# A change to a kernel

A Trainium2 kernel in raw Bass. Each change is traced through the code before it is run; then its result is given, and at the end why.

## The inputs

From the reference program:

~~~python
kernel_name = 'mk_gps_d1_gnn_r8_2c2545'
~~~

The reference program's inputs, by name, type and shape:

~~~text
x: float32 [6250, 256]
src: int32 [106250]
dst: int32 [106250]
L0_gnn_W0_0: float32 [256, 512]
L0_gnn_b0_0: float32 [512]
L0_gnn_W1_0: float32 [256, 512]
L0_gnn_b1_0: float32 [512]
L0_gnn_W0_1: float32 [512, 256]
L0_gnn_b0_1: float32 [256]
L0_gnn_W1_1: float32 [512, 256]
L0_gnn_b1_1: float32 [256]
L0_mix_Wq: float32 [256, 256]
L0_mix_bq: float32 [256]
L0_mix_Wk: float32 [256, 256]
L0_mix_bk: float32 [256]
L0_mix_Wv: float32 [256, 256]
L0_mix_bv: float32 [256]
L0_mix_Wfc: float32 [256, 256]
L0_mix_bfc: float32 [256]
L0_ffn_Wg: float32 [256, 8]
L0_ffn_bg: float32 [8]
L0_ffn_bias: float32 [8]
L0_ffn_W1: float32 [8, 256, 512]
L0_ffn_b1: float32 [8, 512]
L0_ffn_W2: float32 [8, 512, 256]
L0_ffn_b2: float32 [8, 256]
~~~

## The kernel

This version passes the check below. Parts that the changes do not touch are left out, as marked.

~~~python
import concourse.bass as bass
from concourse import mybir
from contextlib import ExitStack
F32, F16, I32 = mybir.dt.float32, mybir.dt.float16, mybir.dt.int32
U32, BF16 = mybir.dt.uint32, mybir.dt.bfloat16
ALU, ACT, AX = mybir.AluOpType, mybir.ActivationFunctionType, mybir.AxisListType
RADD = bass.bass_isa.ReduceOp.add
P = 128
N, D, F, EXPERTS, HEADS = 6250, 256, 512, 8, 8
EDGES = 106250
T = -(-N // P)
LAST = N - (T - 1) * P
E = 832
LASTE = EDGES - (P - 1) * E
STEP = 16
NS = E // STEP
CAP = 20
WIN = P * CAP
U = T + 1
PACK = 7
RB = 10
DA, DB, DJ = 8, 16, 13
ABLK = T + 1
STORE = ((0, 5), (5, 9), (9, 13))
TC = T + 3
QB = 4
Q = TC // QB
LEAD = 3
S = 2048.0
W = 7
HALF = ((0, 4), (4, 3))
OVROW = T * P
BLK = 256
NBLK = (2 * N + EXPERTS * (BLK - 1)) // BLK
REG = -(-(N + BLK) // BLK) * BLK
SPARE_ROW = EXPERTS * REG
ROWS = SPARE_ROW + BLK
RING = 6
CNT = 300
EPS = 1e-5
def gps_layer(nc, io):
    ctx = ExitStack()
    with ctx:
        ctx.enter_context(nc.allow_non_contiguous_dma(reason="bias columns"))
        def sb(name, shape, dt=F32):
            return ctx.enter_context(nc.sbuf_tensor(name, shape, dt))
        def sem(name):
            return ctx.enter_context(nc.semaphore(name))
        feat_dram = nc.dram_tensor("feat_dram", [(T + 1) * P, 2 * D], F16).ap()
        sum_dram = nc.dram_tensor("sum_dram", [(T + 2) * P, 2 * D], F32).ap()
        a_dram = nc.dram_tensor("a_dram", [T, P, ABLK * P], F16).ap()
        ends_dram = nc.dram_tensor("ends_dram", [2, P, E], I32).ap()
        w_dram = nc.dram_tensor("w_dram", [EXPERTS, P, 8 * F], F16).ap()
        rows_dram = nc.dram_tensor("rows_dram", [ROWS, 2 * D], F16).ap()
        y_dram = nc.dram_tensor("y_dram", [NBLK * BLK, D], F32).ap()
        xT_dram = nc.dram_tensor("xT_dram", [T * P, D], F32).ap()
        RW = sb("RW", [P, 2 * 8 * F + T * 2 * D], F16)
# ... lines 58 to 61 left out
        class Words:
            def __init__(self):
                self.at = 0
            def i32(self, n):
                self.at += n
                assert self.at <= T * D, self.at
                return R3i[:, self.at - n:self.at]
            def f32(self, n):
                self.at += n
                assert self.at <= T * D, self.at
                return R3[:, self.at - n:self.at]
            def f16(self, n):
                n = -(-n // 2)
                self.at += n
                assert self.at <= T * D, self.at
                return R3h[:, 2 * (self.at - n):2 * self.at]
        wr = Words()
        NK, NG = PACK * CAP, T // PACK
        eD = wr.i32(E)
        wS, wD = wr.i32(T * CAP), wr.i32(T * CAP)
        uI, tI, sI, dI = (wr.i32(NK) for _ in range(4))
        uF, tF, badF, ownF, movF = (wr.f32(NK) for _ in range(5))
        key1 = wr.f16(T * CAP)
        key2, val2, low2k = (wr.f16(T * CAP * 2).rearrange("p (c k) -> p c k", k=2) for _ in range(3))
        within = wr.f32(T * CAP)
        at_pairs = wr.at
        same = wr.f16(PACK * CAP * CAP)
        ahead = wr.f16(PACK * CAP * CAP)
        wr.at = at_pairs
        below = wr.f16(T * NS)
        sampI = wr.i32(NS)
        sampF = wr.f16(NS)
        cntS = wr.f16(U)
        cntF = wr.f32(T)
        wr.at = at_pairs
        cover = wr.f16(T * TC)
        wr.at = 0
        digitI = wr.i32((T + 1) * TC)
        TT = sb("TT", [P, (T + 1) * TC], F16)
        TU = sb("TU", [P, (T + 1) * TC], F16)
        iotaR = sb("iotaR", [P, P], F16)
        iotaU = sb("iotaU", [P, U], F16)
        tiles = sb("tiles", [P, T])
        back = sb("back", [P, T])
        half = sb("half", [P, 1])
        earlier = sb("earlier", [P, CAP * CAP], F16)
# ... lines 108 to 158 left out
        BIG = 17330
# ... lines 160 to 162 left out
        def BB(q):
            return q % 4 if q < 12 else 4
        def blocks(q):
            return QB if q < Q - 1 else 2
        def Y4(i):
            return 4 + (i % 3 if i < 6 else 3)
        banks = [ctx.enter_context(nc.psum_tensor(f"bank{i}", [P, 512], F32)) for i in range(8)]
        bank0h = banks[0][:, :].bitcast(F16)
        class Space:
            def __init__(self, at=0):
                self.at = at
            def f32(self, *shape):
                n = 1
                for s in shape:
                    n *= s
                ap = big[:, self.at:self.at + n]
                self.at += n
                assert self.at <= BIG, self.at
                return ap
            def f16(self, *shape):
                n = 1
                for s in shape:
                    n *= s
                ap = bigh[:, 2 * self.at:2 * self.at + n]
                self.at += -(-n // 2)
                assert self.at <= BIG, self.at
                return ap
            def i32(self, *shape):
                n = 1
                for s in shape:
                    n *= s
                ap = bigi[:, self.at:self.at + n]
                self.at += n
                assert self.at <= BIG, self.at
                return ap
        sp1 = Space()
        OH = [sp1.f16(CAP * U) for _ in range(2)]
        at_L = sp1.at
        V = [sp1.f16(CAP * 2 * U) for _ in range(3)]
        R1 = [sp1.f16(CAP * P) for _ in range(2)]
        at_T = at_L + 4 * 2 * D
        sqs = big[:, at_T:at_T + 1024]
        base = [sp1.f16(U) for _ in range(2)]
        prod = sp1.f16(CAP * U)
        held = sp1.f32(CAP)
        rank2 = sp1.f16(CAP * 2).rearrange("p (c k) -> p c k", k=2)
        A12 = sp1.f16(2 * T * U).rearrange("p (k n) -> p k n", k=2)
        xs = sp1.f32(D + 1)
        xlo = sp1.f32(D)
        Gs = sp1.f32(2 * (D + 1)).rearrange("p (k n) -> p k n", k=2)
        Wq, Wk, Wv, Wfc = (sp1.f32(2 * D).rearrange("p (k n) -> p k n", k=2) for _ in range(4))
        hmask = sp1.f32(2 * D).rearrange("p (k n) -> p k n", k=2)
        xin = [sp1.f32(D) for _ in range(2)]
        xst = [sp1.f32(D) for _ in range(2)]
        sp2 = Space(at_L)
        WkT, WvT, B1s, PTs = (sp2.f32(2 * D).rearrange("p (k n) -> p k n", k=2) for _ in range(4))
        assert sp2.at <= at_T
        sp2 = Space(at_T + 1024)
        WfT, Rs = (sp2.f32(2 * D).rearrange("p (k n) -> p k n", k=2) for _ in range(2))
        bqc = sp1.f32(2)
        rows = sp1.f32(9 * D).rearrange("p (r n) -> p r n", r=9)
        BK, BV, BFC, B01, B11, SV, SK, ZB, SPARE = range(9)
        sp3b = Space()
        OT = [sp3b.f16(P * QB).rearrange("p (b m) -> p b m", b=QB) for _ in range(Q)]
        OU = [sp3b.f16(P * QB).rearrange("p (b m) -> p b m", b=QB) for _ in range(Q)]
        at_ab = 2 * sp3b.at
        Ab = [sp3b.f16(QB * P) for _ in range(Q)]
        AB = [bigh[:, i * ABLK * P:(i + 1) * ABLK * P] for i in range(2)]
# ... lines 231 to 241 left out
        seen = sp3b.f16(8)
# ... lines 243 to 270 left out
        Z, Y = spz.f16(14 * DB), spz.f16(P)
# ... lines 272 to 306 left out
        TOP = BIG - (4 * T * 2 + 2 * NBLK + 8 + 8 + 8 * 8 + NBLK + 8 * 5 + 24 + 8 + 2 * P // 2 + 16)
# ... lines 308 to 322 left out
        for s in (sp3b, spo, sp5, sp6):
            assert s.at <= TOP, (s.at, TOP)
        for s in (sp1, sp4):
            assert s.at <= lasting, (s.at, lasting)
        assert spo.at + EXPERTS * D <= TOP, (spo.at, TOP)
        bankh = [b[:, :].bitcast(F16) for b in banks]
        def w1(e, part, k, f):
            return RW[:, bass.ds(e * (8 * F) + (part * 2 * F + k * F + f * P), P)]
        def w2(e, part, f):
            return RW[:, bass.ds(e * (8 * F) + ((2 + part) * 2 * F + f * D), D)]
# ... lines 333 to 339 left out
        s_oh = sem("s_oh")
        s_val = sem("s_val")
        s_before = sem("s_before")
        s_base = sem("s_base")
# ... lines 344 to 463 left out
            def stretch(t):
                g = t // PACK
                if t % PACK == 0 and g >= 3:
                    sp.wait_ge(s_window[g % 3], (g // 3) * 2 * PACK * 16)
                r = sp.value_load(winI[0:1, t:t + 1], min_val=0, max_val=EDGES - WIN)
                for end, arr in (("src", wS), ("dst", wD)):
                    sp.dma_start(arr[:, t * CAP:(t + 1) * CAP],
                                 io[end][bass.ds(r, WIN)].rearrange("(p c) -> p c", c=CAP))\
                      .then_inc(s_window[g % 3], 16)
# ... lines 473 to 510 left out
            def load4(g, par):
                rows4 = xT_dram[g * (W * P):(g + 1) * (W * P), :] if isinstance(g, int) else \
                    xT_dram[bass.ds(g * (W * P), W * P), :]
                sp.dma_start(xT4[par].rearrange("p (t c) -> p t c", t=W),
                             rows4.rearrange("(t p) c -> p t c", p=P)).then_inc(s_x4[par], 16)
# ... lines 516 to 532 left out
            def load_a(t, par, free=None):
                if free is not None:
                    sp.wait_ge(s_ap[1], free)
                for h, (n0, n1) in enumerate(((0, 6 * QB * P), (6 * QB * P, ABLK * P))):
                    rows_a = a_dram[t, :, n0:n1] if isinstance(t, int) else \
                        a_dram[bass.ds(t, 1), :, n0:n1].rearrange("a p c -> (a p) c")
                    sp.dma_start(AB[par][:, n0:n1], rows_a).then_inc(s_A[par][h], 16)
# ... lines 540 to 548 left out
            def rows_x(t):
                sp.wait_ge(s_xrf, t + 1)
                sp.dma_start(xres, io["x"][bass.ds(t * P, P), :]).then_inc(s_xr, 16)
# ... lines 552 to 568 left out
            def load5(b, par):
                sp.wait_ge(s_tx, b + 1)
                r = sp.value_load(rowI[0:1, bass.ds(b, 1)], min_val=0, max_val=SPARE_ROW)
                sp.dma_start(xb5[par].rearrange("p j n -> p (j n)"),
                             rows_dram[bass.ds(r, BLK), :].rearrange("(p j) c -> p (j c)", j=2))\
                  .then_inc(s_xb[par], 16)
            def store5(b, par):
                sp.wait_ge(s_da, b + 3)
                sp.dma_start(y_dram[bass.ds(b * BLK, BLK), :].rearrange("(p j) c -> p (j c)", j=2), y5[par])\
                  .then_inc(s_yst[par], 16)
# ... lines 579 to 595 left out
        def _(pool):
            allow = dict(allow_small_or_imprecise_dtypes=True)
            nc.gpsimd.iota(zrow[:, :], [[0, 1]], base=OVROW, channel_multiplier=1, **allow)
            nc.gpsimd.iota(iotaR[:, :], [[1, P]], base=0, channel_multiplier=0, **allow)
            nc.gpsimd.iota(iotaU[:, :], [[1, U]], base=0, channel_multiplier=0, **allow)
            nc.gpsimd.iota(tiles[:, :], [[1, T]], base=0, channel_multiplier=0, **allow)
            nc.gpsimd.iota(back[:, :], [[-1, T]], base=T, channel_multiplier=0, **allow)
            nc.gpsimd.iota(digitA[:, :], [[DB, DA]], base=0, channel_multiplier=0, **allow)
            nc.gpsimd.iota(digitB[:, :], [[1, DB]], base=0, channel_multiplier=0, **allow)
            nc.gpsimd.iota(lane[:, :], [[0, 1]], base=0, channel_multiplier=1)
            nc.gpsimd.memset(samej[:, :], 1.0)
            nc.gpsimd.memset(ones16, 1.0)
            nc.gpsimd.memset(earlier[:, :], 1.0)
            nc.gpsimd.memset(flip[:, :], 0.0)
            nc.gpsimd.memset(lower, 1.0)
            nc.gpsimd.memset(pads[:, :], OVROW)
            pool.drain()
            nc.gpsimd.affine_select(out=lower, in_=lower, compare_op=ALU.is_ge, fill=0.0,
                                    base=-1, pattern=[[1, P]], channel_multiplier=-1)
            sj = samej[:, :].rearrange("p (j b) -> p j b", b=DB)
            nc.gpsimd.affine_select(out=sj, in_=sj, compare_op=ALU.is_ge, fill=0.0, base=0,
                                    pattern=[[-DA, DJ], [0, DB]], channel_multiplier=1)
            pool.drain()
            nc.gpsimd.affine_select(out=sj, in_=sj, compare_op=ALU.is_ge, fill=0.0, base=DA - 1,
                                    pattern=[[DA, DJ], [0, DB]], channel_multiplier=-1)
# ... lines 621 to 656 left out
            def wait(s, n):
                pool.drain()
                pool.wait_ge(s, n)
                nc.gpsimd.tensor_tensor(pwait[:, 0:1], ones[:, 0:1], ones[:, 0:1], ALU.add)
# ... lines 661 to 728 left out
            def weights(e):
                if e:
                    pool.wait_ge(s_we, 16 * e)
                pool.dma_start(RW[:, e * 8 * F:(e + 1) * 8 * F], w_dram[e, :, :]).then_inc(s_we, 16)
# ... lines 733 to 735 left out
            def scatter(t, par, rows=P):
                wait(s_slot2, t + 1)
                for k in range(2):
                    pool.indirect_dma_start(
                        out=rows_dram, out_offset=bass.IndirectOffsetOnAxis(ap=slot2[par][0:rows, k:k + 1], axis=0),
                        in_=xrow[par][0:rows, :], in_offset=None).then_inc(s_sx[par], 16)
# ... lines 742 to 760 left out
        def _(dve):
# ... lines 762 to 779 left out
            def wide(ap, shape):
                return ap.rearrange("p (a n) -> p a n", a=1).to_broadcast(shape)
            def deep(ap, shape):
                return ap.rearrange("p (n a) -> p n a", a=1).to_broadcast(shape)
            def twice(ap, n, m):
                return ap.rearrange("p n (a k) -> p n a k", a=1).to_broadcast([P, n, m, 2])
            def inturn(ap, n, m):
                return ap.rearrange("p (a m k) -> p a m k", a=1, k=2).to_broadcast([P, n, m, 2])
            dve.wait_ge(s_edges, 48)
# ... lines 789 to 794 left out
            bv = below.rearrange("p (t n) -> p t n", t=T)
            v.tensor_tensor(bv, deep(tiles[:, :], [P, T, NS]), wide(sampF, [P, T, NS]), ALU.is_gt)
            dve.drain()
            v.tensor_reduce(cntF, bv, AX.X, ALU.add)
            dve.drain()
            v.tensor_copy(cntS[:, 0:T], cntF).then_inc(s_start, 1)
# ... lines 801 to 815 left out
            dve.drain()
            v.tensor_scalar(winI[:, :], winF[:, :], 0.0, float(EDGES - WIN), ALU.max, ALU.min).then_inc(s_start, 1)
            def prepare(g):
                sl = slice(g * NK, (g + 1) * NK)
                dve.wait_ge(s_window[g % 3], (g // 3 + 1) * 2 * PACK * 16)
                v.tensor_scalar(uI, wS[:, sl], 7, None, ALU.logical_shift_right)
                v.tensor_scalar(tI, wD[:, sl], 7, None, ALU.logical_shift_right)
                v.tensor_scalar(sI, wS[:, sl], P - 1, None, ALU.bitwise_and)
                v.tensor_scalar(dI, wD[:, sl], P - 1, None, ALU.bitwise_and)
                dve.drain()
                v.tensor_copy(uF, uI)
                v.tensor_copy(tF, tI)
                v.tensor_scalar(val2[:, sl, :], deep(sI, [P, NK, 2]), 1.0, None, ALU.add)
                v.tensor_scalar(low2k[:, sl, :], deep(dI, [P, NK, 2]), 1.0, None, ALU.add)
                dve.drain()
                def tile(ap):
                    return ap.rearrange("p (t c) -> p t c", c=CAP)
                mine = deep(tiles[:, g * PACK:(g + 1) * PACK], [P, PACK, CAP])
                v.tensor_tensor(tile(badF), tile(tF), mine, ALU.not_equal)
                v.tensor_tensor(tile(ownF), tile(uF), mine, ALU.is_equal)
                dve.drain()
                v.scalar_tensor_tensor(out=tile(movF), in0=tile(ownF), scalar=half[:, 0:1],
                                       in1=deep(back[:, g * PACK:(g + 1) * PACK], [P, PACK, CAP]),
                                       op0=ALU.mult, op1=ALU.mult)
                v.scalar_tensor_tensor(out=tF, in0=badF, scalar=64.0, in1=uF, op0=ALU.mult, op1=ALU.add)
                dve.drain()
                v.tensor_tensor(key1[:, sl], tF, movF, ALU.add)
                v.tensor_tensor(key2[:, sl, :], deep(tF, [P, NK, 2]), deep(movF, [P, NK, 2]), ALU.add)
                dve.drain()
                for i in range(PACK):
                    ks = slice(g * NK + i * CAP, g * NK + (i + 1) * CAP)
                    v.tensor_tensor(same[:, i * CAP * CAP:(i + 1) * CAP * CAP].rearrange("p (a m k) -> p a m k", a=CAP, k=2),
                                    inturn(key1[:, ks], CAP, CAP // 2), twice(key2[:, ks, :], CAP, CAP // 2), ALU.is_equal)
                dve.drain()
                v.tensor_tensor(ahead.rearrange("p (i n) -> p i n", i=PACK),
                                same.rearrange("p (i n) -> p i n", i=PACK),
                                wide(earlier[:, :], [P, PACK, CAP * CAP]), ALU.mult)
                dve.drain()
                v.tensor_reduce(within[:, sl], ahead.rearrange("p (c n) -> p c n", n=CAP), AX.X, ALU.add)
                dve.drain()
            def onehots(t, par):
                sl = slice(t * CAP, (t + 1) * CAP)
                oh = OH[par].rearrange("p (c m k) -> p c m k", c=CAP, k=2)
                if t >= 2:
                    dve.wait_ge(s_before, t - 1)
                v.tensor_tensor(oh, inturn(iotaU[:, :], CAP, U // 2), twice(key2[:, sl, :], CAP, U // 2),
                                ALU.is_equal).then_inc(s_oh, 1)
                dve.drain()
                if t >= 3:
                    dve.wait_ge(s_filed, t - 2)
                vv = V[t % 3].rearrange("p (c j m k) -> p c j m k", c=CAP, j=2, k=2)
                v.tensor_tensor(vv[:, :, 0, :, :], oh, twice(low2k[:, sl, :], CAP, U // 2), ALU.mult)
                v.tensor_tensor(vv[:, :, 1, :, :], oh, twice(val2[:, sl, :], CAP, U // 2), ALU.mult).then_inc(s_val, 1)
            def ranks(t, par):
                sl = slice(t * CAP, (t + 1) * CAP)
                dve.wait_ge(s_base, t + 1)
                v.tensor_tensor(prod.rearrange("p (c u) -> p c u", u=U), OH[par].rearrange("p (c u) -> p c u", u=U),
                                wide(base[par], [P, CAP, U]), ALU.mult)
                dve.drain()
                v.tensor_reduce(held, prod.rearrange("p (c u) -> p c u", u=U), AX.X, ALU.add)
                dve.drain()
                v.tensor_tensor(rank2, deep(held, [P, CAP, 2]), deep(within[:, sl], [P, CAP, 2]), ALU.add)
                dve.drain()
                if t >= 2:
                    dve.wait_ge(s_filed, t - 1)
                v.tensor_tensor(R1[par].rearrange("p (c m k) -> p c m k", c=CAP, k=2),
                                inturn(iotaR[:, :], CAP, P // 2), twice(rank2, CAP, P // 2),
                                ALU.is_equal).then_inc(s_rank, 1)
            def variance(t):
                dve.wait_ge(s_x[t % 2], 16 * (t // 2) + 16)
                v.bn_stats(stats[:, :], xin[t % 2])
                dve.drain()
                v.bn_aggr(mv[:, :], stats[:, :]).then_inc(s_stat, 1)
            def normal(t):
                dve.wait_ge(s_std, t + 1)
                v.reciprocal(rstd[:, :], rstd[:, :])
                dve.drain()
                dve.wait_ge(s_xt, t + 1)
                v.tensor_scalar(xs[:, 0:D], xin[t % 2], mv[:, 0:1], rstd[:, 0:1],
                                ALU.subtract, ALU.mult).then_inc(s_xn, 1)
            def low(t):
                dve.wait_ge(s_xhi, t + 1)
                dve.wait_ge(s_xlo, t + 1)
                v.scalar_tensor_tensor(out=xlo, in0=xs[:, 0:D], scalar=S, in1=R2[:, bass.ds(t * 2 * D, D)],
                                       op0=ALU.mult, op1=ALU.subtract).then_inc(s_xl, 1)
# ... lines 901 to 912 left out
            tv, uv = (x[:, 0:T * TC].rearrange("p (t u) -> p t u", u=TC) for x in (TT, TU))
            dst, src = (A12[:, i, :].rearrange("p (t u) -> p t u", u=U) for i in range(2))
            for i, (tab, own) in enumerate(((tv, dst), (uv, src))):
                for b in range(T // RB + 1):
# ... lines 917 to 921 left out
            dve.drain()
            hd, ld = (A12[:, i, 0:(T - 1) * U + T:U + 1] for i in range(2))
            v.tensor_copy(TT[:, 0:T * TC:TC + 1], hd)
            v.tensor_copy(TU[:, 0:T * TC:TC + 1], ld)
# ... lines 926 to 936 left out
            dve.drain()
            v.tensor_reduce(small[:, 56:57], cover, AX.X, ALU.add).then_inc(s_flag, 1)
            dve.wait_ge(s_fp, 2)
            v.tensor_scalar(fit[:, :], banks[4][:, 0:1], float(2 * EDGES), None, ALU.is_equal)
# ... lines 941 to 948 left out
            def copied(ins):
                ins.then_inc(s_vm, 1)
            def k2(ap):
                return ap.rearrange("p (k n) -> p k n", k=2)
# ... lines 953 to 1006 left out
            def pairs(n, q, col):
                if q == 0:
                    dve.drain()
                    for kd, tab in zip(keys, (TT, TU)):
                        v.tensor_scalar(kd[:, :, :], deep(tab[:, bass.ds(col, TC)], [P, TC, 2]), 1.0, None, ALU.mult)
                    dve.drain()
                dve.wait_ge(s_bl, n + 1)
                for out, kd in ((OT, keys[0]), (OU, keys[1])):
                    last = v.tensor_tensor(out[q].rearrange("p b (m k) -> p b m k", k=2),
                                           inturn(iotaB[:, :], QB, P // 2), twice(kd[:, q * QB:(q + 1) * QB, :], QB, P // 2),
                                           ALU.is_equal)
                last.then_inc(s_oo, 1)
            def digits(t):
                v.tensor_scalar(keyb, deep(TTb[:, bass.ds(t * TC, TC)], [P, TC, 2]), 1.0, None, ALU.mult)
                dve.drain()
                if not isinstance(t, int):
                    dve.wait_ge(s_hist, 3 * t - 2)
                elif t:
                    dve.wait_ge(s_hist, 3 * t - 2)
                v.tensor_tensor(oneA.rearrange("p (c m k) -> p c m k", c=TC, k=2),
                                inturn(digitA[:, :], TC, DA // 2), twice(keys[0][:, :, :], TC, DA // 2), ALU.is_lt)
                v.tensor_tensor(oneB.rearrange("p (c m k) -> p c m k", c=TC, k=2),
                                inturn(digitB[:, :], TC, DB // 2), twice(keyb, TC, DB // 2), ALU.is_equal).then_inc(s_hvec, 1)
            def paired(t):
                dve.wait_ge(s_hist, 3 * t + 1)
                n = DJ * DA
                v.tensor_tensor(Z[0:n, 0:DJ * DB], banks[6][0:n, 0:DJ * DB], samej[0:n, :], ALU.mult).then_inc(s_hvec, 1)
            def spread(t):
                dve.wait_ge(s_hist, 3 * t + 2)
                n = 7 * DB
                v.tensor_tensor(Y[0:n, :].rearrange("p (a b) -> p a b", b=DB),
                                banks[6][0:n, D:D + DA].rearrange("p (n a) -> p n a", a=1).to_broadcast([n, DA, DB]),
                                sameb[0:n, :].rearrange("p (a n) -> p a n", a=1).to_broadcast([n, DA, DB]),
                                ALU.mult).then_inc(s_hvec, 1)
            def degree(t):
                dve.wait_ge(s_hist, 3 * t + 3)
                v.tensor_scalar(dg[:, 0:1], banks[6][:, CNT:CNT + 1], degF[:, bass.ds(t, 1)], 1.0, ALU.add, ALU.max)\
                 .then_inc(s_hvec, 1)
                dve.drain()
                v.reciprocal(dg[:, 1:2], dg[:, 0:1])
                dve.drain()
                v.tensor_scalar(dg[:, 2:3], dg[:, 1:2], 1.0 / S, None, ALU.mult)
                v.tensor_scalar(rd2[:, bass.ds(t, 1)], dg[:, 1:2], small[:, 53:54], None, ALU.mult)
            def finish1(t):
                dve.wait_ge(s_ag[0], t + 3)
                v.scalar_tensor_tensor(out=aggc, in0=aggr[:, D:2 * D], scalar=1.0 / S, in1=aggr[:, 0:D],
                                       op0=ALU.mult, op1=ALU.add)
                dve.drain()
                v.scalar_tensor_tensor(out=aggn, in0=aggc, scalar=dg[:, 2:3],
                                       in1=R3[:, bass.ds(t * D, D)],
                                       op0=ALU.mult, op1=ALU.add).then_inc(s_an[0], 1)
            def place1(t):
                dve.wait_ge(s_at, t + 1)
                v.tensor_scalar(R3[:, bass.ds(t * D, D)], banks[6][:, 0:D], 1.0, None, ALU.mult).then_inc(s_ac, 1)
# ... lines 1061 to 1076 left out
            def normal2(t):
                dve.wait_ge(s_d2, t + 1)
                v.reciprocal(x2r, x2r)
                dve.drain()
                v.tensor_scalar(x2n, R3[:, bass.ds(t * D, D)], x2m[:, 0:1], x2r, ALU.subtract, ALU.mult)\
                 .then_inc(s_n2, 1)
            def low2(t, par):
                dve.wait_ge(s_h2, t + 1)
                v.scalar_tensor_tensor(out=xrow[par][:, D:2 * D], in0=x2n, scalar=S, in1=xrow[par][:, 0:D],
                                       op0=ALU.mult, op1=ALU.subtract).then_inc(s_l2, 1)
            def logits2(t, par, rows=P):
                dve.wait_ge(s_lp, t + 1)
                v.tensor_reduce(lraw, banks[6][:, D:D + 24].rearrange("p (g n) -> p n g", g=3),
                                AX.X, ALU.add).then_inc(s_lr, 1)
                dve.drain()
                v.scalar_tensor_tensor(out=lgt, in0=lraw, scalar=1.0 / S, in1=gb, op0=ALU.mult, op1=ALU.add)
# ... lines 1093 to 1101 left out
                dve.drain()
                v.tensor_tensor(pick[par], wide(iota8[:, :], [P, 2, 8]), deep(mif[:, bass.ds(t * 2, 2)], [P, 2, 8]), ALU.is_equal)
                dve.drain()
                v.tensor_tensor(oneh[par][0:rows, :], pick[par][0:rows, 0, :], pick[par][0:rows, 1, :], ALU.add)\
                 .then_inc(s_oneh, 1)
            def slots2(t, par):
                dve.wait_ge(s_prefix, t + 1)
                v.tensor_tensor(seen, seen, oneh[par], ALU.add)
                v.tensor_tensor(at8, banks[6][:, CNT:CNT + 8], base8, ALU.add).then_inc(s_cr, 1)
                dve.drain()
                v.tensor_tensor(at16, pick[par], wide(at8, [P, 2, 8]), ALU.mult)
                dve.drain()
                v.tensor_reduce(at2, at16, AX.X, ALU.add)
                dve.drain()
                v.tensor_copy(placef[:, bass.ds(t * 2, 2)], at2)
                v.tensor_copy(slot2[par], at2).then_inc(s_slot2, 1)
            def tables():
# ... lines 1119 to 1128 left out
                dve.drain()
                v.tensor_reduce(endf, tri8, AX.X, ALU.add)
                dve.drain()
                v.tensor_tensor(cntf, endf, nbf, ALU.subtract)
                v.tensor_tensor(past, deep(iotab, [P, NBLK, 8]), wide(endf, [P, NBLK, 8]), ALU.is_ge)
                dve.drain()
                v.scalar_tensor_tensor(out=shift8, in0=cntf, scalar=float(BLK), in1=base8,
# ... lines 1136 to 1147 left out
            def overflow(L, rd):
                with dve.Fori(0, E) as c:
                    for i in range(2):
# ... lines 1151 to 1153 left out
                        if L == 0:
# ... lines 1155 to 1160 left out
                            v.tensor_scalar(oHt, iotaU[:, :], otF, None, ALU.is_equal)
                            v.tensor_scalar(oHl, iotaR[:, :], olF, None, ALU.is_equal).then_inc(s_oh49, 1)
                        dve.drain()
                        v.tensor_copy(oB, obf.to_broadcast([P, P])).then_inc(s_o1[L], 1)
# ... lines 1165 to 1168 left out
                        dve.drain()
                        v.tensor_reduce(oc, oM, AX.X, ALU.add)
                        v.scalar_tensor_tensor(out=od, in0=zrow[:, 0:1], scalar=float(P), in1=obf,
                                               op0=ALU.add, op1=ALU.subtract)
# ... lines 1173 to 1206 left out
            def tile1(t, early=None):
                for q in range(Q):
                    pairs(t * Q + q, q, t * TC + q * QB)
                    if early is not None:
                        if q == 2:
                            paired(early)
                        if q == 7:
                            spread(early)
                        if q == 10:
                            degree(early)
                digits(t)
# ... lines 1218 to 1229 left out
            def tile4(n, i):
                dve.wait_ge(s_yh, n + 1)
                bank = banks[Y4(i)]
                v.scalar_tensor_tensor(out=R3[:, bass.ds(n * D, D)], in0=bank[:, D:2 * D], scalar=unsc,
                                       in1=zb[:, :], op0=ALU.mult, op1=ALU.add)
                dve.wait_ge(s_yl, n + 1)
                v.scalar_tensor_tensor(out=ylo, in0=bank[:, 0:D], scalar=ysc, in1=R2[:, bass.ds(n * 2 * D, D)],
                                       op0=ALU.mult, op1=ALU.subtract).then_inc(s_zc, 1)
            def low4(g):
                for h, (t0, tn) in enumerate(HALF):
                    for f in range(4):
                        dve.wait_ge(s_hr, g * 8 + 4 * h + f + 5)
                        v.tensor_tensor(hlo4[:, f, t0 * P:(t0 + tn) * P], h4[f][:, 0:tn * P],
                                        hhi4[:, f, t0 * P:(t0 + tn) * P], ALU.subtract).then_inc(s_hl, 1)
# ... lines 1244 to 1264 left out
            def lows(e):
                dve.wait_ge(s_wh, e + 1)
                sf = sc6.bitcast(F32)
                for j in range(2):
                    last = v.scalar_tensor_tensor(
                        out=wout[:, (2 * j + 1) * 2 * F:(2 * j + 2) * 2 * F], in0=wraw[:, j * 2 * F:(j + 1) * 2 * F],
                        scalar=sf[:, j:j + 1], in1=wout[:, 2 * j * 2 * F:(2 * j + 1) * 2 * F],
                        op0=ALU.mult, op1=ALU.subtract)
                last.then_inc(s_wo, 1)
# ... lines 1274 to 1306 left out
            def iterate2(t, last, before):
                if last:
                    normal2(last[0])
                if before:
                    slots2(*before)
                if last:
                    low2(last[0], last[1])
                    logits2(last[0], last[1])
                finish2(t)
# ... lines 1316 to 1337 left out
            dve.drain()
            v.tensor_tensor(match, deep(mif, [P, 2 * T, 8]), wide(iota8[:, :], [P, 2 * T, 8]), ALU.is_equal)
            dve.drain()
            v.tensor_tensor(match, match, wide(shift8, [P, 2 * T, 8]), ALU.mult)
            dve.drain()
            v.tensor_reduce(at98, match, AX.X, ALU.add)
            dve.drain()
            v.tensor_tensor(place_at, placef, at98, ALU.add)
            def split5(b, par):
                dve.wait_ge(s_dp, b + 1)
                for h in range(2):
                    dve.wait_ge(s_ua, b * 2 + (4 + h + 1))
                    sl = slice(h * 2 * BLK, (h + 1) * 2 * BLK)
                    v.tensor_copy(hhi[par][:, sl], h32[par][:, sl])
                    dve.drain()
                    v.tensor_tensor(hlo[par][:, sl], h32[par][:, sl], hhi[par][:, sl], ALU.subtract)\
                     .then_inc(s_us, 1)
            def leave5(b, par, half):
                e = dve.value_load(expI[0:1, bass.ds(b, 1)], min_val=0, max_val=EXPERTS - 1)
                dve.wait_ge(s_dp, b + 3)
                dve.wait_ge(s_yst[par], half * 16 + 16)
                v.scalar_tensor_tensor(out=y5[par].rearrange("p (j n) -> p j n", j=2),
                                       in0=banks[6 + par][:, :].rearrange("p (j n) -> p j n", j=2),
                                       scalar=csA[:, bass.ds(e, 1)],
                                       in1=b2b[:, bass.ds(e, 1), :].to_broadcast([P, 2, D]),
                                       op0=ALU.mult, op1=ALU.add).then_inc(s_da, 1)
# ... lines 1364 to 1384 left out
        def _(act):
            a = nc.scalar
            act.wait_ge(s_const, 2)
            for n, c in ((1, s_xlo), (4, s_ab), (2, s_ag[0]), (2, s_ag[1]),
                         (4, s_hr), (1, s_yl), (4, s_ua), (2, s_xc)):
                a.activation(cred[:, 0:1], ones[:, 0:1], ACT.Copy).then_inc(c, n)
                act.drain()
            def base1(t):
                act.wait_ge(s_before, t + 1)
                if t >= 2:
                    act.wait_ge(s_rank, t - 1)
                a.activation(base[t % 2], banks[t % 2][:, 0:U], ACT.Copy).then_inc(s_base, 1)
            def table1(t):
                act.wait_ge(s_filed, t + 1)
                a.activation(A12[:, :, t * U:(t + 1) * U],
                             banks[2 + t % 2][:, 0:2 * U].rearrange("p (k u) -> p k u", k=2), ACT.Copy)\
                 .then_inc(s_table, 1)
            def place1(t):
                act.wait_ge(s_xt, t + 2)
                if t >= 2:
                    act.wait_ge(s_xT[t % 2], 16 * (t // 2))
                a.activation(xst[t % 2], banks[5][:, 0:D], ACT.Copy).then_inc(s_xtc, 1)
            def deviation1(t):
                act.wait_ge(s_stat, t + 1)
                a.activation(rstd[:, :], mv[:, 1:2], ACT.Sqrt, bias=epsc[:, :]).then_inc(s_std, 1)
            def parts1(t):
                act.wait_ge(s_xn, t + 1)
                a.activation(R2[:, bass.ds(t * 2 * D, D)], xs[:, 0:D], ACT.Copy, scale=S).then_inc(s_xhi, 1)
                place1(t)
                act.wait_ge(s_xl, t + 1)
                a.activation(R2[:, bass.ds(t * 2 * D + D, D)], xlo, ACT.Copy, scale=S).then_inc(s_xlo, 1)
            base1(0)
            for t in range(T):
# ... lines 1418 to 1426 left out
            for j, src in enumerate((W0s, W1s, bhs[:, :], Wc[:, :, 0:D], Wc[:, :, D:2 * D])):
                dst = sqs[:, 0:4] if j == 2 else sqs.rearrange("p (k n) -> p k n", k=2 if j < 2 else 4)
                last = a.activation(dst, src, ACT.Square, accum_out=small[:, 35 + j:36 + j])
                act.drain()
            a.activation(cred[:, 1:2], ones[:, 0:1], ACT.Copy).then_inc(s_sq, 1)
            act.wait_ge(s_sp, 1)
            a.activation(small[:, 40:45], banks[3][:, 0:5], ACT.Sqrt).then_inc(s_sr, 1)
            def evac(t, q):
                n = t * Q + q
                for g, (lo, hi) in enumerate(STORE):
                    if q == lo:
                        act.wait_ge(s_st[g], t * 16 + 16)
                act.wait_ge(s_bl, n + 1 + Q)
                act.wait_ge(s_ap[0], n + 1)
                n = blocks(q) * P
                a.activation(Ab[q][:, 0:n], banks[BB(q)][:, 0:n], ACT.Copy).then_inc(s_ab, 1)
            def copy(L, t, bank):
                act.wait_ge(s_ap[L], t + 1 if L else (t + 1) * Q + Q)
                act.wait_ge(s_an[L], t + 1)
                a.activation(aggr, bank[:, :], ACT.Copy).then_inc(s_ag[L], 1)
            def deviation(t):
                act.wait_ge(s_v2, t + 1)
                a.activation(x2r, x2m[:, 1:2], ACT.Sqrt, bias=epsc[:, :]).then_inc(s_d2, 1)
            def high2(t, par, half):
                act.wait_ge(s_n2, t + 1)
                if half is not None:
                    act.wait_ge(s_sx[par], half * 32)
                a.activation(xrow[par][:, 0:D], x2n, ACT.Copy, scale=S).then_inc(s_h2, 1)
            def turned2(t):
                act.wait_ge(s_t2, t + 1)
                a.activation(xtg, bankh[6][:, 0:2 * D], ACT.Copy).then_inc(s_g2, 1)
            def iterate(L, t, last, bank):
                if L == 0:
                    for q in range(Q):
                        evac(t + (q + LEAD) // Q, (q + LEAD) % Q)
                elif last:
                    deviation(last[0])
                    high2(*last)
                    turned2(last[0])
                copy(L, t, bank)
# ... lines 1467 to 1485 left out
            def squares(e):
                act.wait_ge(s_wl, 48 * e + 48)
                a.activation(wsq, wraw[:, 0:2 * F], ACT.Square, accum_out=sq3[:, 0:1])
                act.drain()
                a.activation(wsq, wraw[:, 2 * F:4 * F], ACT.Square, accum_out=sq3[:, 1:2])
                act.drain()
                a.activation(wsq[:, 0:4], braw, ACT.Square, accum_out=sq3[:, 2:3])
                act.drain()
                a.activation(cred[:, 1:2], ones[:, 0:1], ACT.Copy).then_inc(s_wq, 1)
                act.drain()
            def norms(e):
                act.wait_ge(s_wr, e + 1)
                a.activation(nr3, nr3, ACT.Sqrt).then_inc(s_wt, 1)
            def highs(e):
                act.wait_ge(s_wc, e + 1)
                sf = sc6.bitcast(F32)
                for j in range(2):
                    last = a.activation(wout[:, 2 * j * 2 * F:(2 * j + 1) * 2 * F], wraw[:, j * 2 * F:(j + 1) * 2 * F],
                                        ACT.Copy, scale=sf[:, j:j + 1])
                last.then_inc(s_wh, 1)
            act.wait_ge(s_ac, 1 + T)
            act.wait_ge(s_sc2, 1)
            a.activation(WcP[0], Wc[:, :, :], ACT.Copy, scale=csc).then_inc(s_ch, 1)
            squares(0)
            norms(0)
            highs(0)
            with act.Fori(0, T // W) as g:
# ... lines 1513 to 1523 left out
                for i in range(W):
                    n = g * W + i
                    act.wait_ge(s_yp, n + 1 + W)
                    a.activation(R2[:, bass.ds(n * 2 * D, D)],
                                 banks[Y4(i)][:, 0:D], ACT.Copy, scale=ysc).then_inc(s_yh, 1)
                    act.wait_ge(s_zc, n + 4)
                    a.activation(R2[:, bass.ds(n * 2 * D + D, D)], ylo, ACT.Copy, scale=S).then_inc(s_yl, 1)
                    if i == 0:
                        squares(g + 1)
# ... lines 1533 to 1540 left out
            def turn5(b, par):
                act.wait_ge(s_tx, b + 3)
                act.wait_ge(s_up, b * 2 + 2)
                a.activation(xt5[par].rearrange("p c n -> p (c n)"), bankh[4 + par][:, :], ACT.Copy).then_inc(s_xc, 1)
            def relu5(b, par):
                e = act.value_load(expI[0:1, bass.ds(b, 1)], min_val=0, max_val=EXPERTS - 1)
                for f in range(4):
                    if f % 2 == 0:
                        act.wait_ge(s_up, b * 2 + (4 + f // 2 + 1))
                        act.wait_ge(s_us, b * 2 + (f // 2 + 1))
                    last = a.activation(h32[par][:, f * BLK:(f + 1) * BLK],
                                 banks[2 * par + f // 2][:, (f % 2) * BLK:(f % 2 + 1) * BLK], ACT.Relu,
                                 bias=b1A[:, bass.ds(e * 4 + f, 1)], scale=iscA[:, bass.ds(e, 1)])
                    if f % 2 == 1:
                        last.then_inc(s_ua, 1)
# ... lines 1556 to 1565 left out
        def _(pe):
# ... lines 1567 to 1573 left out
            def before1(t, par):
                pe.wait_ge(s_oh, t + 1)
                if t >= 2:
                    pe.wait_ge(s_base, t - 1)
                for c in range(CAP):
                    last = mm(banks[par][:, 0:U], lower, OH[par][:, c * U:(c + 1) * U], start=(c == 0), stop=(c == CAP - 1))
                last.then_inc(s_before, 1)
            def file1(t, par):
                pe.wait_ge(s_val, t + 1)
                pe.wait_ge(s_rank, t + 1)
                if t >= 2:
                    pe.wait_ge(s_table, t - 1)
                for c in range(CAP):
                    last = mm(banks[2 + par][:, 0:2 * U], R1[par][:, c * P:(c + 1) * P],
                              V[t % 3][:, c * 2 * U:(c + 1) * 2 * U], start=(c == 0), stop=(c == CAP - 1))
                last.then_inc(s_filed, 1)
            def gram(t):
                pe.wait_ge(s_xn, t + 1)
                pe.wait_ge(s_xtc, t + 1)
                for h in range(2):
                    nc.tensor.transpose(banks[5][:, h * P:(h + 1) * P], xs[:, h * P:(h + 1) * P], ident[:, :])
                for h in range(2):
                    last = mm(banks[6 + h][:, 0:D + 1], xs[:, h * P:(h + 1) * P], xs[:, 0:D + 1],
                              start=False, stop=False)
                last.then_inc(s_xt, 1)
            pe.wait_ge(s_start, 2)
# ... lines 1600 to 1608 left out
            for i in range(2):
                for b in range(T // RB + 1):
                    n = min(RB, T - b * RB)
                    if i:
                        pe.wait_ge(s_mrg, b + 1)
                    mm(banks[b][:, 0:n * U], flip[:, :], A12[:, 1 - i, b * RB * U:(b * RB + n) * U],
                       start=True, stop=True).then_inc(s_rev, 1)
            pe.wait_ge(s_flag, 1)
# ... lines 1617 to 1686 left out
            def build(n, q):
                pe.wait_ge(s_oo, n + 1)
                pe.wait_ge(s_ab, n + 1)
                for c in range(QB):
                    own = q == Q - 1 and c >= 1
                    o = 1 if own else c
                    last = mm(banks[BB(q)][:, o * P:(o + 1) * P], OU[q][:, c, :], OT[q][:, c, :],
                              start=(not own or c == 1), stop=(not own or c == QB - 1))
                last.then_inc(s_bl, 1)
            def apply(L, t, q, bank, blk):
                for c in range(blocks(q)):
                    u = q * QB + c
                    src = R2[:, u * 2 * D:(u + 1) * 2 * D] if u < T else R2[:, bass.ds(t * (2 * D), 2 * D)]
                    last = mm(bank[:, :], blk(q, c), src, start=(u == 0), stop=(u == T))
                return last
            def hist(t):
                pe.wait_ge(s_hvec, 4 * t + 1)
                if not isinstance(t, int):
                    pe.wait_ge(s_ac, t)
                for g in range(QB):
                    last = mm(banks[6][0:DJ * DA, 0:DJ * DB], oneA[:, g * DJ * DA:(g + 1) * DJ * DA],
                              oneB[:, g * DJ * DB:(g + 1) * DJ * DB], start=(g == 0), stop=(g == QB - 1))
                last.then_inc(s_hist, 1)
            def fold(t):
                pe.wait_ge(s_hvec, 4 * t + 2)
                n = DJ * DA
                mm(banks[6][0:7 * DB, D:D + DA], Z[0:n, 0:7 * DB], stepA[0:n, :], start=True, stop=False)
                mm(banks[6][0:7 * DB, D:D + DA], Z[0:n, 7 * DB:14 * DB], stepA[0:n, :], start=False, stop=True)\
                 .then_inc(s_hist, 1)
            def degrees(t):
                pe.wait_ge(s_hvec, 4 * t + 3)
                mm(banks[6][:, CNT:CNT + 1], Y[0:7 * DB, :], ones16[0:7 * DB, 0:1], start=True, stop=True)\
                  .then_inc(s_hist, 1)
            def transposed(t):
                pe.wait_ge(s_an[0], t + 2)
                if isinstance(t, int):
                    pe.wait_ge(s_ac, t + 1)
                else:
                    pe.wait_ge(s_hvec, 4 * t + 8)
                for h in range(2):
                    last = nc.tensor.transpose(banks[6][:, h * P:(h + 1) * P], aggn[:, h * P:(h + 1) * P], ident[:, :])
                last.then_inc(s_at, 1)
            def transposed2(t, par):
                pe.wait_ge(s_l2, t + 1)
                pe.wait_ge(s_lr, t + 1)
                pe.wait_ge(s_cr, t + 1)
                for c in range(4):
                    last = nc.tensor.transpose(bankh[6][:, c * P:(c + 1) * P], xrow[par][:, c * P:(c + 1) * P],
                                               ident16[:, :])
                last.then_inc(s_t2, 1)
            def gate(t):
                pe.wait_ge(s_g2, t + 1)
                for part in range(2):
                    for k in range(2):
                        last = mm(banks[6][:, D:D + 24], xtg[:, (2 * part + k) * P:(2 * part + k + 1) * P],
                                  gpart[:, k, :, :].rearrange("p g n -> p (g n)"),
                                  start=(part + k == 0), stop=(part + k == 2))
                last.then_inc(s_lp, 1)
            def before2(t, par):
                pe.wait_ge(s_oneh, t + 1)
                mm(banks[6][:, CNT:CNT + 8], lower, oneh[par], start=True, stop=False)
                mm(banks[6][:, CNT:CNT + 8], ones16, seen, start=False, stop=True).then_inc(s_prefix, 1)
# ... lines 1749 to 1776 left out
            def tiles1():
                tile1(0, banks[5], False)
                with pe.Fori(0, T // 2) as k:
                    tile1(2 * k + 1, banks[7])
                    tile1(2 * k + 2, banks[5])
            def tiles2():
                tile2(0, 0, 0, None, None, banks[5])
                pe.wait_ge(s_gv, 2)
                tile2(1, 1, 0, (0, 0), None, banks[7])
                tile2(2, 0, 1, (1, 1), (0, 0), banks[5])
                with pe.Fori(1, T // 2) as k:
                    tile2(2 * k + 1, 1, k, (2 * k, 0), (2 * k - 1, 1), banks[7])
                    tile2(2 * k + 2, 0, k + 1, (2 * k + 1, 1), (2 * k, 0), banks[5])
# ... lines 1790 to 1801 left out
            def hidden(g, par, need):
                pe.wait_ge(s_x4[par], need)
                for h, (t0, tn) in enumerate(HALF):
                    xv = xT4[par][:, t0 * D:(t0 + tn) * D].rearrange("p (t k n) -> p t k n", t=tn, k=2)
                    av = R3[:, bass.ds(g * (W * D) + t0 * D, tn * D)].rearrange("p (t k n) -> p t k n", t=tn, k=2)
                    for f in range(4):
                        j = 4 * h + f
# ... lines 1809 to 1812 left out
                        for k in range(2):
                            last = mm(o, W1s[:, k, f * P:(f + 1) * P], av[:, :, k, :], start=False, stop=(k == 1))
                        last.then_inc(s_hp, 1)
                pe.wait_ge(s_cl, 1)
# ... lines 1817 to 1851 left out
            def turned5(b, par, half):
                pe.wait_ge(s_xb[par], half * 16 + 16)
                pe.wait_ge(s_xc, b + 1)
                for c in range(4):
                    for j in range(2):
                        last = nc.tensor.transpose(bankh[4 + par][:, (2 * c + j) * P:(2 * c + j + 1) * P],
                                                   xb5[par][:, j, c * P:(c + 1) * P], ident16[:, :])
                last.then_inc(s_tx, 1)
# ... lines 1860 to 1898 left out
_INS = ["x", "src", "dst", "L0_gnn_W0_0", "L0_gnn_b0_0", "L0_gnn_W1_0", "L0_gnn_b1_0", "L0_gnn_W0_1",
# ... lines 1900 to 1902 left out
def kernel(**inputs):
# ... lines 1904 to 1909 left out
    for name in _INS:
        a = _np.ascontiguousarray(inputs[name])
        arrays[f"in_{name}_dram"] = a
        io[name] = nc.dram_tensor(f"in_{name}_dram", a.shape, _mybir.dt.from_np(a.dtype), kind="ExternalInput").ap()
    io["out"] = nc.dram_tensor("out_dram", (N, D), _mybir.dt.float32, kind="ExternalOutput").ap()
# ... lines 1915 to 1918 left out
~~~

## The check

Each version is built for the chip and then run in the instruction-level simulator with its race detector on. The run must end, and the outputs must be finite and agree with the reference within bounds. A version can fail by a data race, a semaphore race, a deadlock, NaN or inf, wrong values, a read of memory that it has not written, or a refusal by the build. The simulator fills memory that was never written with NaN and refuses most reads of bytes that still belong to an earlier tile.

## Change 1, to the kernel above

~~~diff
--- before.py
+++ after.py
@@ -30,6 +30,7 @@
 W = 7
 HALF = ((0, 4), (4, 3))
 OVROW = T * P
+RANKS = 96
 BLK = 256
 NBLK = (2 * N + EXPERTS * (BLK - 1)) // BLK
 REG = -(-(N + BLK) // BLK) * BLK
@@ -82,7 +83,8 @@
         uI, tI, sI, dI = (wr.i32(NK) for _ in range(4))
         uF, tF, badF, ownF, movF = (wr.f32(NK) for _ in range(5))
         key1 = wr.f16(T * CAP)
-        key2, val2, low2k = (wr.f16(T * CAP * 2).rearrange("p (c k) -> p c k", k=2) for _ in range(3))
+        key2, ends = (wr.f16(T * CAP * 2).rearrange("p (c k) -> p c k", k=2) for _ in range(2))
+        endsF = ends.rearrange("p c k -> p (c k)").bitcast(F32)
         within = wr.f32(T * CAP)
         at_pairs = wr.at
         same = wr.f16(PACK * CAP * CAP)
@@ -199,7 +201,7 @@
         OH = [sp1.f16(CAP * U) for _ in range(2)]
         at_L = sp1.at
         V = [sp1.f16(CAP * 2 * U) for _ in range(3)]
-        R1 = [sp1.f16(CAP * P) for _ in range(2)]
+        R1 = [sp1.f16(CAP * RANKS) for _ in range(2)]
         at_T = at_L + 4 * 2 * D
         sqs = big[:, at_T:at_T + 1024]
         base = [sp1.f16(U) for _ in range(2)]
@@ -605,6 +607,9 @@
             nc.gpsimd.iota(lane[:, :], [[0, 1]], base=0, channel_multiplier=1)
             nc.gpsimd.memset(samej[:, :], 1.0)
             nc.gpsimd.memset(ones16, 1.0)
+            pool.drain()
+            nc.gpsimd.memset(A12[RANKS:P, :, :], 0.0)
+            pool.drain()
             nc.gpsimd.memset(earlier[:, :], 1.0)
             nc.gpsimd.memset(flip[:, :], 0.0)
             nc.gpsimd.memset(lower, 1.0)
@@ -825,8 +830,8 @@
                 dve.drain()
                 v.tensor_copy(uF, uI)
                 v.tensor_copy(tF, tI)
-                v.tensor_scalar(val2[:, sl, :], deep(sI, [P, NK, 2]), 1.0, None, ALU.add)
-                v.tensor_scalar(low2k[:, sl, :], deep(dI, [P, NK, 2]), 1.0, None, ALU.add)
+                v.tensor_scalar(ends[:, sl, 0], dI, 1.0, None, ALU.add)
+                v.tensor_scalar(ends[:, sl, 1], sI, 1.0, None, ALU.add)
                 dve.drain()
                 def tile(ap):
                     return ap.rearrange("p (t c) -> p t c", c=CAP)
@@ -851,7 +856,13 @@
                                 same.rearrange("p (i n) -> p i n", i=PACK),
                                 wide(earlier[:, :], [P, PACK, CAP * CAP]), ALU.mult)
                 dve.drain()
-                v.tensor_reduce(within[:, sl], ahead.rearrange("p (c n) -> p c n", n=CAP), AX.X, ALU.add)
+                av = ahead.rearrange("p (c n) -> p c n", n=CAP)
+                sv = same[:, 0:NK * CAP // 2].rearrange("p (c n) -> p c n", n=CAP // 2)
+                v.tensor_tensor(sv, av[:, :, 0:CAP // 2], av[:, :, CAP // 2:CAP], ALU.add)
+                dve.drain()
+                v.tensor_tensor(sv[:, :, 0:4], sv[:, :, 0:4], sv[:, :, 6:10], ALU.add)
+                dve.drain()
+                v.tensor_reduce(within[:, sl], sv[:, :, 0:6], AX.X, ALU.add)
                 dve.drain()
             def onehots(t, par):
                 sl = slice(t * CAP, (t + 1) * CAP)
@@ -863,23 +874,26 @@
                 dve.drain()
                 if t >= 3:
                     dve.wait_ge(s_filed, t - 2)
-                vv = V[t % 3].rearrange("p (c j m k) -> p c j m k", c=CAP, j=2, k=2)
-                v.tensor_tensor(vv[:, :, 0, :, :], oh, twice(low2k[:, sl, :], CAP, U // 2), ALU.mult)
-                v.tensor_tensor(vv[:, :, 1, :, :], oh, twice(val2[:, sl, :], CAP, U // 2), ALU.mult).then_inc(s_val, 1)
+                v.tensor_tensor(V[t % 3].bitcast(F32).rearrange("p (c u) -> p c u", c=CAP),
+                                OH[par].rearrange("p (c u) -> p c u", c=CAP), deep(endsF[:, sl], [P, CAP, U]),
+                                ALU.mult).then_inc(s_val, 1)
             def ranks(t, par):
                 sl = slice(t * CAP, (t + 1) * CAP)
                 dve.wait_ge(s_base, t + 1)
                 v.tensor_tensor(prod.rearrange("p (c u) -> p c u", u=U), OH[par].rearrange("p (c u) -> p c u", u=U),
                                 wide(base[par], [P, CAP, U]), ALU.mult)
                 dve.drain()
-                v.tensor_reduce(held, prod.rearrange("p (c u) -> p c u", u=U), AX.X, ALU.add)
+                pv = prod.rearrange("p (c u) -> p c u", u=U)
+                v.tensor_tensor(pv[:, :, 0:U // 2 - 1], pv[:, :, 0:U // 2 - 1], pv[:, :, U // 2 + 1:U], ALU.add)
+                dve.drain()
+                v.tensor_reduce(held, pv[:, :, 0:U // 2 + 1], AX.X, ALU.add)
                 dve.drain()
                 v.tensor_tensor(rank2, deep(held, [P, CAP, 2]), deep(within[:, sl], [P, CAP, 2]), ALU.add)
                 dve.drain()
                 if t >= 2:
                     dve.wait_ge(s_filed, t - 1)
                 v.tensor_tensor(R1[par].rearrange("p (c m k) -> p c m k", c=CAP, k=2),
-                                inturn(iotaR[:, :], CAP, P // 2), twice(rank2, CAP, P // 2),
+                                inturn(iotaR[:, 0:RANKS], CAP, RANKS // 2), twice(rank2, CAP, RANKS // 2),
                                 ALU.is_equal).then_inc(s_rank, 1)
             def variance(t):
                 dve.wait_ge(s_x[t % 2], 16 * (t // 2) + 16)
@@ -1396,8 +1410,8 @@
                 a.activation(base[t % 2], banks[t % 2][:, 0:U], ACT.Copy).then_inc(s_base, 1)
             def table1(t):
                 act.wait_ge(s_filed, t + 1)
-                a.activation(A12[:, :, t * U:(t + 1) * U],
-                             banks[2 + t % 2][:, 0:2 * U].rearrange("p (k u) -> p k u", k=2), ACT.Copy)\
+                a.activation(A12[0:RANKS, :, t * U:(t + 1) * U],
+                             banks[2 + t % 2][0:RANKS, 0:2 * U].rearrange("p (u k) -> p k u", k=2), ACT.Copy)\
                  .then_inc(s_table, 1)
             def place1(t):
                 act.wait_ge(s_xt, t + 2)
@@ -1584,7 +1598,7 @@
                 if t >= 2:
                     pe.wait_ge(s_table, t - 1)
                 for c in range(CAP):
-                    last = mm(banks[2 + par][:, 0:2 * U], R1[par][:, c * P:(c + 1) * P],
+                    last = mm(banks[2 + par][0:RANKS, 0:2 * U], R1[par][:, c * RANKS:(c + 1) * RANKS],
                               V[t % 3][:, c * 2 * U:(c + 1) * 2 * U], start=(c == 0), stop=(c == CAP - 1))
                 last.then_inc(s_filed, 1)
             def gram(t):
~~~

### Trace

1. Hunks in order:
- Constants: `RANKS = 96`.
- `Words`: `val2` and `low2k` (980 words each) become one `ends`, viewed as `endsF` in fp32. Everything from `within` on moves down by 980 words.
- `Space`: each `R1` is CAP*96 instead of CAP*128 halves, so later `sp1` items move down by 640 words.
- Pool: drain, memset of `A12[RANKS:P]`, drain.
- `prepare`: two strided writes into `ends`, and the `within` reduce becomes two fp16 adds plus a reduce over 6.
- `onehots`: one fp32 multiply fills `V`.
- `ranks`: one fold of `prod`, a reduce over 26, and a 96-wide one-hot.
- `table1`: partitions 0:96, PSUM order (u k).
- `file1`: 96 output partitions.

2. Constants: T = ceil(6250/128) = 49, U = 50, NK = 7*20 = 140, TC = 52, Q = 13. `ends` holds 49*20*2 = 1960 halves = 980 words, so `endsF` is [P, 980], one word per edge slot. For t=0 the slice is 0:20, for t=24 it is 480:500, for t=48 it is 960:980. All are in range.

3. Does the fp32 multiply carry the two halves intact? `ends[:, sl, 0]` is dI+1 and `ends[:, sl, 1]` is sI+1, each an integer from 1 to 128 because of `bitwise_and` with 127. As fp16 these run from 0x3C00 to 0x5800. The high half then gives a normal positive fp32, neither NaN nor subnormal. The Trainium skill's VectorE page gives fp32 compute, and a product by 1.0 is exact, so the low 16 mantissa bits stay. Times 0.0 gives 0 in both halves. The multiply is bit-exact.

4. Layout: `V[t % 3].bitcast(F32)` is 20*50 = 1000 words, exactly the 2000 halves. Chunk c starts at half c*100, which is `c * 2 * U` in `file1`. Inside it the order is (u, k), with k=0 dst and k=1 src. `table1` reads `"p (u k) -> p k u"`, so A12 plane 0 is dst and plane 1 src, the order of the old j=0 and j=1. Operand shapes are [P,20,50] three times.

5. Ordering of `V` and `OH`: the `oh` write is followed by `dve.drain()`. `dve.wait_ge(s_filed, t - 2)` still stands before the V write: t=3 waits for 1, which is file1(0), the last reader of V[0]; t=48 waits for 46, which is file1(45), and 45%3 = 48%3 = 0. One `s_val` increment per tile remains, and file1(t) waits for t+1.

6. Who writes `ends` before its first read? The two `tensor_scalar` calls follow the drain after sI and dI, and another drain comes before later work. `onehots` reads the slices of the group being used, on the same queue, after the drained end of `prepare`. The old names appear nowhere else in printed code.

7. The fold in `prepare`: `sv` uses halves 0:1400 of `same` (2800 long). Its source `ahead` is separate, and the multiply that read `same` is drained. Columns 0:10 add 10:20. Then 0:4 add 6:10, leaving 0..5 for the reduce, so each of ten is counted once. Values are at most 20, exact in fp16. Each stage is drained, and the in-place add reads and writes the same positions.

8. The fold in `ranks`: U//2-1 = 24 columns 0:24 add 26:50; the reduce takes 0:26, including 24 and 25. A row has at most one nonzero, so no rounding arises. Drains separate all three operations.

9. `R1` and matmul: chunk c is halves c*96:(c+1)*96, the last ending at 1920. The output starts at partition 0 and spans three full quadrants, with `start` on c=0 and 100 fp32 columns in one bank. `table1` reads only 0:96. PSUM rows 96:128 are not read from this result.

10. Does rank 96 or above lose edges? Ranks start at 0 (strict `lower` plus `earlier`). The average off-own pair is about 106250/2401 = 44. Own edges are split by `half` into two columns. If self loops are among them, about 128+42 = 170 land in the two together, and one column can come near 96 or pass it. Can that silently corrupt? A lost slot leaves a zero in the table, and `fit` compares a count with `float(2 * EDGES)`. The `overflow` path exists beside it, with its guard left out. The printed lines point to a count test and a fallback rather than silent loss, but the margin depends on the data.

11. A12 rows 96:128: the flip matmul contracts over all 128 partitions, so these rows must be finite. The Pool memset covers both planes with zero, at start partition 96. PE also needs `flip`, memset later on Pool and after the added drain, so the order that makes `flip` visible covers A12 as well; `s_const` is signalled in left-out lines. `table1` writes 0:96 only, so the zeros survive. After reversal they add nothing.

12. New offsets in `big`: OH 0..1000, V 1000..4000, R1 4000..5920, base and the rest to 6510, A12 6510..8960, xs to 9217, xlo to 9473, Gs to 9987, Wq from 9987, rows to 15877. `at_T` = 3048; WfT and Rs cover 4072..5096, inside R1 still. Rs now touches R1[1] (from 4960), last read by file1(47), which precedes file1(48) on PE. The Trainium skill's TensorE page gives matmuls starting and completing in program order, so completion of file1(48) covers it.

13. Overlap with the next phase: OT/OU take 0..6656, so A12's first 146 words now lie under OU[12]. DVE writes OU only in `pairs`, after the merge, whose PE reads of A12 it consumes through `s_rev`, and after the diagonal copies `hd` and `ld`, followed by drains. Gs now lies under Ab[11] and Ab[12] (9472..9984), but for its last 3 words. `evac` writes those only after `s_bl`, from `build`, which PE issues after its weight products. The weight-phase lines are left out, and nothing printed shows a late reader of Gs or Wq.

14. `Words`: at_pairs falls by 980, and `below`, `cover` and `same` move together. digitI takes words 0..2600, still inside eD, wS and wD (2792 words).

15. Forecast: no fault follows from the printed lines. The riskiest new access is the flip read of A12 rows 96:128, closed by `nc.gpsimd.memset(A12[RANKS:P, :, :], 0.0)`. What stays open is the 96-rank limit against the drawn edges, guarded by `fit`, and the 640-word shift against left-out overlays. A pass is the likelier result.

Verdict before the run: it passes the check (chance of passing: 77 in 100).

### Result

The version passed the check.

## Why change 1 passed

A near version failed with a data race:

~~~text
RaceCondition: Serialization hazard (Pool instruction with Q7 core 6 writing SBUF partitions 96-111 then Pool instruction with Q7 core 0 writing SBUF partitions 96-111): the earlier instruction is Pool instruction #15 and engine Pool is only synchronized with Pool instructions through #4 when the current instruction issues; two Q7 cores both reading, or both writing, the same 16 SBUF partitions at the same time can corrupt data and hang the Pool engine (seen on trn2 hardware). Make the Pool engine wait for the earlier instruction's completion before it issues the current one.
Earlier instruction:
[cut]
~~~

From that version to this one:

~~~diff
--- before.py
+++ after.py
@@ -608,5 +608,7 @@
             nc.gpsimd.memset(samej[:, :], 1.0)
             nc.gpsimd.memset(ones16, 1.0)
+            pool.drain()
             nc.gpsimd.memset(A12[RANKS:P, :, :], 0.0)
+            pool.drain()
             nc.gpsimd.memset(earlier[:, :], 1.0)
             nc.gpsimd.memset(flip[:, :], 0.0)
@@ -859,8 +861,7 @@
                 v.tensor_tensor(sv, av[:, :, 0:CAP // 2], av[:, :, CAP // 2:CAP], ALU.add)
                 dve.drain()
-                v.tensor_tensor(av[:, :, 0:4], sv[:, :, 0:4], sv[:, :, 6:10], ALU.add)
-                v.tensor_copy(av[:, :, 4:6], sv[:, :, 4:6])
-                dve.drain()
-                v.tensor_reduce(within[:, sl], av[:, :, 0:6], AX.X, ALU.add)
+                v.tensor_tensor(sv[:, :, 0:4], sv[:, :, 0:4], sv[:, :, 6:10], ALU.add)
+                dve.drain()
+                v.tensor_reduce(within[:, sl], sv[:, :, 0:6], AX.X, ALU.add)
                 dve.drain()
             def onehots(t, par):
~~~

The easiest place to break was the new `nc.gpsimd.memset(A12[RANKS:P, :, :], 0.0)`. Its operand starts at partition 96, and Pool counts its Q7 cores from the operand's start, so core 0 writes partitions 96-111. In the full-height memsets just before it, such as `memset(ones16, 1.0)`, core 6 writes those partitions. Separate buffers do not help, because the rule concerns two cores on the same 16 partitions.

The `pool.drain()` ahead of the memset orders this. The near version lacks it and stopped with "Q7 core 6 writing SBUF partitions 96-111 then Pool instruction with Q7 core 0". The message gives the earlier instruction only as #15, so the exact memset is not named; a full-height one above is likely.

The second `pool.drain()` covers the mirror case, core 0 in this memset and then core 6 in `memset(earlier[:, :], 1.0)`. With only that drain missing: not run.

The rule comes from the message and the settled start-partition count. The GPSIMD page supports its basis: consecutive Pool instructions are no barrier between cores.

On a chip. No chip run of this version is shown, and a pass in the simulator leaves that open.

The trace in hindsight. The forecast was right, but the trace missed the main risk. Step 11 came nearest: it noted "at start partition 96" and used the added drain only to order `flip` and A12 for PE, never asking which core serves partitions 96-111. Step 15 therefore named the flip read as riskiest, closed by the memset alone.

The recounted offsets, folds, 146-word overlap and semaphore values hold.

The pass settles, for the drawn inputs, the doubts on the 96-rank limit (step 10) and on the moved overlays (steps 12 to 14), in the simulator. Steps 10, 11 and 13 leaned in part on left-out lines: the overflow guard, the `s_const` signal and the weight phase.

To carry over. When a change adds a Pool compute instruction whose operand starts at another partition than its Pool neighbours, map the Q7 cores from each start and look for a completion order, here `pool.drain()`, on both sides, even when the buffers differ.
